# A change to a kernel

A Trainium2 kernel in raw Bass. Each change is traced through the code before it is run; then its result is given, and at the end why.

## The inputs

From the reference program:

~~~python
kernel_name = 'mk_xattn_ffn_d2_seqx_r4_af35d9'
~~~

The reference program's inputs, by name, type and shape:

~~~text
x: float32 [1, 2048, 256]
ctx_1024: float32 [1, 1601, 256]
mask_Bx1x1xS2_ff1: float32 [1, 1, 1, 1601]
mask_BxS2_bf0: bool [1, 1601]
L0_xattn_wq: float32 [256, 256]
L0_xattn_bq: float32 [256]
L0_xattn_wk: float32 [256, 256]
L0_xattn_bk: float32 [256]
L0_xattn_wv: float32 [256, 256]
L0_xattn_bv: float32 [256]
L0_xattn_wo: float32 [256, 256]
L0_xattn_bo: float32 [256]
L0_ffn_g_shared: float32 [256]
L0_ffn_W1_s: float32 [2, 256, 1024]
L0_ffn_b1_s: float32 [2, 1024]
L0_ffn_W2_s: float32 [2, 1024, 256]
L0_ffn_b2_s: float32 [2, 256]
L0_ffn_g_routed: float32 [256]
L0_ffn_W1_r: float32 [8, 256, 1024]
L0_ffn_b1_r: float32 [8, 1024]
L0_ffn_W2_r: float32 [8, 1024, 256]
L0_ffn_b2_r: float32 [8, 256]
L0_ffn_centroids: float32 [256, 8]
L1_xattn_Wq: float32 [256, 256]
L1_xattn_bq: float32 [256]
L1_xattn_Wk: float32 [256, 256]
L1_xattn_bk: float32 [256]
L1_xattn_Wv: float32 [256, 256]
L1_xattn_bv: float32 [256]
L1_xattn_Wo: float32 [256, 256]
L1_xattn_bo: float32 [256]
L1_ffn_theta: float32 [256, 256]
L1_ffn_phi: float32 [256, 256]
L1_ffn_theta_noise: float32 [256, 256]
L1_ffn_phi_noise: float32 [256, 256]
~~~

## The kernel

This version passes the check below. Parts that the changes do not touch are left out, as marked.

~~~python
import concourse.bass as bass
from concourse import mybir
from contextlib import ExitStack
F32 = mybir.dt.float32
BF16 = mybir.dt.bfloat16
F16 = mybir.dt.float16
F32R = mybir.dt.float32r
U8 = mybir.dt.uint8
ALU = mybir.AluOpType
ACT = mybir.ActivationFunctionType
AX = mybir.AxisListType
P = 128
S = 2048
KV = 1601
D = 256
DH = D // P
# ... lines 17 to 21 left out
CH = 512
NC = S // CH
TPC = CH // P
GROUP = 32
QH = P // GROUP
NQ = H // QH
UNITS = NC * NQ
PARTS = 2
PRODUCTS = ((0, 0), (0, 1), (1, 0))
HALF = P // 2
BLOCK_HEADS = P // HD
E_S, E_R = 2, 8
NE = E_S + E_R
HID = 1024
HT = HID // P
KCH = [(n, min(CH, KV - n)) for n in range(0, KV, CH)]
BCH = [(n, CH) for n in range(0, KV - CH, CH)] + [(KV - 66, 66)]
K_STACK = [0, 0, 1]
Q_STACK = [0, 1, 0]
SHIFT_ROW = HD * len(K_STACK)
MASK_ROW = SHIFT_ROW + PARTS
STACK = MASK_ROW + PARTS
WSCALE = 64.0
SAFE_SCORE = 68.0
LAMBDA = 3.0
# ... lines 47 to 52 stand in the diff
CUTS = NE * 4 * 2
CUTS_PER_UNIT = CUTS // UNITS
C_RING = 3
T = 256
MAX_STEPS = 2 * S // T + E_R - 1
SLOTS = (MAX_STEPS + 2) * T
FILLS = 10
WARM = 24
LN_EPS = 1e-5
RMS_EPS = float(2.0 ** -23)
ROUND = 1.5 * 2.0 ** 23
PAIRS = 2 * KT
S_RING = 3
P_RING = 3
Q_RING = 5
GATHERS = 2 * TPC
WAVE_AT = (2, 3, 5, 6, 8, 9)
TWO_PI = 6.283185307179586
class Core:
    pass
def m_of(t):
    return KLAST if t == KT - 1 else P
def side_pieces(layer):
    order = []
    for c in range(NC + 1):
        done, ahead = c >= 1, c + 1 < NC
        turns = [("turn", c + 1, 0), ("turn", c + 1, 1)] if ahead else []
        outs = [("out", c - 1, 0), ("out", c - 1, 1)] if done else []
        asked = [("query", c + 1, 0), ("query", c + 1, 1)] if ahead else []
        back = [("xturn", c - 1, 0), ("xturn", c - 1, 1)] if done else []
        if layer == 0:
            order += outs + turns + asked[:1] + back + asked[1:] + ([("logit", c - 1, 0)] if done else [])
        else:
            order += turns + outs if c >= 1 else outs + turns
            order += asked + back + ([("wave", c - 1, i) for i in range(TPC)] if done else [])
    return {name: n for n, name in enumerate(order)}
def attention(nc, g, layer):
    w = g.attn[layer]
    first = layer == 0
# ... lines 92 to 98 stand in the diff
        prob = sb("prob", [P, P_RING, QH, CH], F32)
        late_base = nc.sbuf_base
        late = sb("late", [P, 14 * CH], F32)
        xn = sb("xn", [P, TPC, D], F32)
        xpT = sb("xpT", [P, PARTS, DH, CH], F16)
        qparts = sb("qparts", [P, DH, PARTS, CH], F32R)
        scratch_base = nc.sbuf_base
        scratch = sb("scratch", [P, CH], F32)
        amat = nc.alloc_sbuf_tensor_at(f"amat_{layer}", [P, DH, P], F32R, offset=scratch_base)
        maskparts = nc.alloc_sbuf_tensor_at(f"maskparts_{layer}", [KT, PARTS, P], F32R, offset=scratch_base + DH * P * 4)
        wqp = sb("wqp", [P, PARTS, DH, D], F16)
        wo = sb("wo", [P, DH, D], F32)
        bo = sb("bo", [P, D], F32)
        bvp = sb("bvp", [P, DH], F32)
        bqk = sb("bqk", [P, 2, DH], F32)
        stats = sb("stats", [P, TPC, 6], F32)
        mv = sb("mv", [P, TPC, 2], F32)
        rstd = sb("rstd", [P, TPC], F32)
        ostats = sb("ostats", [P, TPC, 6], F32)
        omv = sb("omv", [P, TPC, 2], F32)
        ovar, orstd, orms, opow, oscale, ogrow, oshift = (
            sb(n, [P, TPC], F32) for n in ("ovar", "orstd", "orms", "opow", "oscale", "ogrow", "oshift"))
        maskt = sb("maskt", [KT, P], F32)
        masku8 = sb("masku8", [KT, P], U8)
        sizes = sb("sizes", [P, 4], F32)
# ... lines 124 to 139 left out
        wq = flat_prob[:, KT * D + 9 * D:KT * D + 11 * D].rearrange("p (c n) -> p c n", c=DH)
        if not first:
            wk, wv, wq = (g.pre[:, n:n + 2 * D].rearrange("p (c n) -> p c n", c=DH) for n in (0, 2 * D, 9 * D))
            bqrow = g.pre[0:1, 7 * D:9 * D].rearrange("p (b n) -> p b n", b=2)
        slow_kst = flat_prob[:, 0:KV + 1]
        slow_qst = flat_prob[:, KV + 1:KV + 1 + CH]
        M_LOADS = len(K_STACK)
        M_QLOADS = len(Q_STACK) + 1
        Q_LOADS = 2 * len(Q_STACK) + 2
        Q_FIRST = [QH * len(Q_STACK), *[2 * len(Q_STACK)] * (NQ - 1)]
        kparts = nc.alloc_sbuf_tensor_at(f"kparts_{layer}", [P, DH, PARTS, KV + 1], F32R, offset=late_base)
        zrow = late[0:2 * PARTS * H, 13 * CH:14 * CH]
        hpk = late[:, 0:2 * CH].rearrange("p (i s) -> p i s", i=2)
        osum = late[:, 2 * CH:3 * CH]
        spread = late[:, 3 * CH:4 * CH]
        square = [osum, spread]
        on = late[:, 4 * CH:6 * CH].rearrange("p (i d) -> p i d", d=D)
        if first:
            piece = [late[:, 6 * CH:7 * CH], late[:, 7 * CH:8 * CH], more[:, 0:CH]]
            halves = [h.bitcast(F16).rearrange("p (a n) -> p a n", a=2)
                      for h in (late[:, 8 * CH:9 * CH], late[:, 9 * CH:10 * CH], more[:, CH:2 * CH])]
            xhl = late[:, 10 * CH:12 * CH].bitcast(F16).rearrange("p (a h s) -> p a h s", a=2, h=DH)
            xrows = late[:, 12 * CH:14 * CH].bitcast(F16).rearrange("p (t a d) -> p t a d", t=TPC, a=2)
            zeros = late[:, 10 * CH:11 * CH]
        else:
# ... lines 165 to 171 stand in the diff
        pj = [score[1][:, 0, :], score[1][:, 1, :], score[2][:, 0, :]]
        nrm = score[2][:, 1, :]
        slow_score = [banks[:, 4 * i:4 * i + 4, :].rearrange("p b s -> p (b s)") for i in range(2)]
        tailbank = [score[0][:, 0, :], score[0][:, 1, :], score[1][:, 0, :], score[1][:, 1, :]]
        x_loaded = [sem(f"x_loaded{c}") for c in range(NC)]
        wq_loaded, wk_loaded, wv_loaded, wo_loaded = (sem(n) for n in ("wq_loaded", "wk_loaded", "wv_loaded", "wo_loaded"))
        ctx_loaded = [sem(f"ctx_loaded{n}") for n in range(len(KCH))]
        mask_loaded, zero_ready = sem("mask_loaded"), sem("zero_ready")
        prepared, sel_ready, v_cleared, mask_step, maskt_ready, heads_ready = (
            sem(n) for n in ("prepared", "sel_ready", "v_cleared", "mask_step", "maskt_ready", "heads_ready"))
        mask_stored, shift_stored, b_loaded, q_stored = (sem(n) for n in ("mask_stored", "shift_stored", "b_loaded", "q_stored"))
        kmask_loaded, shifts_loaded, m_shifted = sem("kmask_loaded"), sem("shifts_loaded"), sem("m_shifted")
        k_loaded = [sem(f"k_loaded{q}") for q in range(NQ)]
        q_loaded = [sem(f"q_loaded{b}") for b in range(Q_RING)]
        turned, untangled, projected, high_ready, k_split = (
            sem(n) for n in ("turned", "untangled", "projected", "high_ready", "k_split"))
        brow_ready, a_done, a_ready, product_ready, normed, sized = (
            sem(n) for n in ("brow_ready", "a_done", "a_ready", "product_ready", "normed", "sized"))
        widest_ready, flag_step, v_projected, v_ready = (
            sem(n) for n in ("widest_ready", "flag_step", "v_projected", "v_ready"))
        stat_step, var_ready, rstd_ready, xn_ready, q_split = (
            sem(n) for n in ("stat_step", "var_ready", "rstd_ready", "xn_ready", "q_split"))
        scores_done, exp_done, pv_done = sem("scores_done"), sem("exp_done"), sem("pv_done")
        bv_loaded, bo_loaded = sem("bv_loaded"), sem("bo_loaded")
        out_read, chain_step, hpk_done = sem("out_read"), sem("chain_step"), sem("hpk_done")
        side_done, side_free = sem("side_done"), sem("side_free")
# ... lines 198 to 202 left out
        if first:
            early_hidden, early_gelu, early_split = (sem(n) for n in ("early_hidden", "early_gelu", "early_split"))
# ... lines 205 to 219 left out
        m_gathered, m_mask, m_loaded, m_scored, m_topped, m_part, m_parts, m_stored, m_weight, m_step, m_kstored, m_qloaded = (
            sem(f"m_{n}") for n in ("gathered", "mask", "loaded", "scored", "topped", "part", "parts", "stored", "weight", "step", "kstored", "qloaded"))
        block = es.enter_context(nc.Block())
# ... lines 223 to 226 left out
        job = {name: n for n, name in enumerate(jobs)}
        highs = [j for j in jobs if j[0] != "y"]
        high = {name: n for n, name in enumerate(highs)}
# ... lines 230 to 235 left out
        def stack_rows(dram, part, quad, k0, k1):
            o, half = quad // 2, quad % 2
            rows = dram[part, o * P:(o + 1) * P, k0:k1]
# ... lines 239 to 243 left out
        def side_bank(name, c, i):
            u = unit_of(name, c, i)
            return outp[(u + 1) % 2] if u < UNITS else tailbank[at[name, c, i] % len(tailbank)]
# ... lines 247 to 251 left out
        def sides_before(u):
            return sum(unit_of(*name) < u for name in at)
# ... lines 254 to 274 left out
        def _(sp):
# ... lines 276 to 278 left out
            def store_queries(c, parts):
                for o in parts:
                    sp.wait_ge(side_free, at["query", c, o] + 1)
                    sp.dma_start(g.q_dram[:, o * P:(o + 1) * P, c * CH:(c + 1) * CH].rearrange("p r k -> r p k"),
                                 qparts[:, o, :, :].bitcast(F32)).then_inc(q_stored, 16)
            def load_queries(u):
# ... lines 285 to 287 left out
                for s, part in enumerate(Q_STACK):
                    rows = stack_rows(g.q_dram, part, quad, c * CH, (c + 1) * CH)
# ... lines 290 to 316 left out
            def store_operands(c):
                sp.wait_ge(side_free, at["xturn", c, 1] + 1)
# ... lines 319 to 328 left out
            def load_later_queries():
                for u in range(1, NQ):
                    for s, part in enumerate(Q_STACK):
                        rows = stack_rows(g.q_dram, part, u, 0, CH)
# ... lines 333 to 345 left out
            with nc.allow_non_contiguous_dma("bias columns"):
                for i, b in enumerate((w.bq, w.bk)):
# ... lines 348 to 393 left out
            with safe_is_off(sp):
# ... lines 395 to 407 left out
                with sp.Fori(0, DH) as o:
                    with sp.Fori(0, BLOCK_HEADS) as j:
                        h = o * BLOCK_HEADS + j
                        for s, p in enumerate(K_STACK):
                            rows = by_head(g.k_dram[p])[bass.ds(o, 1), bass.ds(j, 1)]
                            sp.dma_start(slow_kst[HD * s:HD * (s + 1), 0:KV], rows.rearrange("o j r k -> (o j r) k")).then_inc(m_loaded, 16)
                        with sp.Fori(0, NC) as c:
                            sp.wait_ge(m_topped, h * NT + c * TPC + 2)
                            for s, p in enumerate(Q_STACK):
# ... lines 417 to 485 left out
        def _(pool):
# ... lines 487 to 489 left out
            def load_projection():
# ... lines 491 to 495 left out
                with nc.allow_non_contiguous_dma("a bias per row of values"):
# ... lines 497 to 619 left out
        def _(act):
# ... lines 621 to 651 left out
            def values(t):
                m = m_of(t)
                act.wait_ge(v_projected, t + 1)
                for b in range(2):
                    src = outp[t % 2][0:m, 0:D].rearrange("p (i b j r) -> p b i j r", i=2, b=2, j=QH)[:, b]
                    dst = v[0:m, t, :, :, :].rearrange("p (i b) j n -> p b i j n", b=2)[:, b, :, :, HD * b:HD * (b + 1)]
                    ins = nc.scalar.activation(dst, src, ACT.Copy)
                    if b:
                        ins.then_inc(v_ready, 1)
# ... lines 661 to 677 left out
            if not first:
                for t in range(V_FIRST[layer]):
                    values(t)
# ... lines 681 to 684 left out
                for t in range(V_FIRST[layer], V_MORE[layer]):
                    values(t)
            for o in range(DH):
                high_part("q", o, 0)
            for t in range(V_MORE[layer], KT):
                values(t)
# ... lines 691 to 693 left out
            for u in range(UNITS):
                for n in range(PAIRS):
# ... lines 696 to 699 left out
                    nc.scalar.activation(prob[0:m, t % P_RING, 2 * (n % 2):2 * (n % 2) + 2, :],
                                         score[G % S_RING][0:m, :, :], ACT.Exp, scale=0.25 / WSCALE).then_inc(exp_done, 1)
            if first:
                act.wait_ge(g.b1_loaded, 16)
                nc.scalar.activation(g.b1[0:1, 1, 0:1], g.b1[0:1, 0, 0:1], ACT.Gelu)
                for k in range(EARLY * HT):
                    act.wait_ge(early_hidden, k + 1)
                    if k >= HB:
                        act.wait_ge(early_split, k - HB + 1)
                    for dst in (g.hid[:, k % HB, :], g.hh[:, k // HT, k % HT, :]):
                        nc.scalar.activation(dst, banks[:, HB + k % HB, :], ACT.Gelu, bias=g.b1[:, 0, k % HT:k % HT + 1],
                                             scale=1.0 / WSCALE).then_inc(early_gelu, 1)
            if not first:
# ... lines 713 to 718 left out
                for h in range(DH):
                    act.wait_ge(side_done, at["xturn", c, h] + 1)
                    nc.scalar.activation(xpT[:, 0, h, :], side_bank("xturn", c, h), ACT.Copy).then_inc(tail_high, 1)
                for i in range(TPC):
                    act.wait_ge(side_done, at["wave", c, i] + 1)
# ... lines 724 to 730 left out
        def _(dve):
# ... lines 732 to 846 left out
            for _, o, n in bounds:
# ... lines 848 to 855 left out
            with safe_is_off(dve):
                nc.vector.memset(g.marker[:], 0.0).then_inc(m_split, DH)
                for c in range(1, NC):
# ... lines 859 to 868 left out
                    for h in range(DH):
                        n = DH * (c - 1) + h + 1
                        dve.wait_ge(m_turned, n)
                        nc.vector.tensor_copy(xpT[:, 0, h, :], banks[:, h, :]).then_inc(m_high, 1)
                        dve.wait_ge(m_high, n)
                        nc.vector.tensor_tensor(xpT[:, 1, h, :], banks[:, h, :], xpT[:, 0, h, :], ALU.subtract).then_inc(m_copied, 1)
# ... lines 875 to 877 left out
                    for o in range(DH):
                        n = DH * (c - 1) + o + 1
                        dve.wait_ge(m_query, n)
                        nc.vector.tensor_scalar(qparts[:, o, 0, :], banks[:, DH + o, :], bqk[:, 0, o:o + 1], None, ALU.add).then_inc(m_step, 1)
                        dve.wait_ge(m_step, n)
                        nc.vector.scalar_tensor_tensor(qparts[:, o, 1, :], banks[:, DH + o, :], bqk[:, 0, o:o + 1],
# ... lines 884 to 901 left out
            def take(name, c, i):
                dve.wait_ge(side_done, at[name, c, i] + 1)
# ... lines 904 to 923 left out
            def cut(k):
                e, q, _ = piece_of(k)
# ... lines 926 to 938 left out
            def split_turned(bank, parts, h):
# ... lines 940 to 942 left out
                nc.vector.tensor_tensor(parts[:, 1, h, :], bank, parts[:, 0, h, :], ALU.subtract).then_inc(side_free, 1)
            def split_early(a, b):
                if first:
                    for k in range(a, b):
                        dve.wait_ge(early_gelu, 2 * k + 2)
                        nc.vector.tensor_tensor(g.hl[:, k // HT, k % HT, :], g.hid[:, k % HB, :], g.hh[:, k // HT, k % HT, :],
                                                ALU.subtract).then_inc(early_split, 1)
            def untangle(c, h):
                split_turned(take("turn", c, h), xpT, h)
            def split_query(c, o):
# ... lines 953 to 958 left out
                nc.vector.scalar_tensor_tensor(qparts[:, o, 1, :], bank, bqk[:, 0, o:o + 1], qparts[:, o, 0, :].bitcast(F32),
                                               ALU.add, ALU.subtract).then_inc(side_free, 1)
            def add_projection(c, i):
# ... lines 962 to 964 left out
                nc.vector.tensor_tensor(g.x[:, t:t + 2, :], g.x[:, t:t + 2, :], bank.rearrange("p (t d) -> p t d", d=D),
                                        ALU.add).then_inc(side_free, 1)
                dve.wait_ge(side_free, at["out", c, i] + 1)
# ... lines 968 to 975 left out
            def out_normalise(c):
# ... lines 977 to 984 left out
                for i, t in enumerate(tiles):
# ... lines 986 to 989 left out
            def add_norm(c):
                if first:
                    dve.wait_ge(oscale_step, 2 * c + 2)
                    dve.wait_ge(on_ready, TPC * (c + 1))
                    for i, t in enumerate(range(c * TPC, (c + 1) * TPC)):
# ... lines 995 to 1002 left out
            def take_logits(c):
# ... lines 1004 to 1006 left out
                nc.vector.tensor_copy(logit[:], bank[:, 0:TPC * 2 * E_R].rearrange("p (t e) -> p t e", t=TPC)).then_inc(side_free, 1)
                dve.wait_ge(side_free, at["logit", c, 0] + 1)
# ... lines 1009 to 1011 left out
            def take_wave(c, i):
# ... lines 1013 to 1019 left out
                nc.vector.tensor_tensor(spread, spread, bank, ALU.mult).then_inc(side_free, 1)
                dve.wait_ge(side_free, at["wave", c, i] + 1)
# ... lines 1022 to 1157 left out
            def take_last_turned(h):
                dve.wait_ge(tail_high, h + 1)
                nc.vector.tensor_tensor(xpT[:, 1, h, :], side_bank("xturn", NC - 1, h), xpT[:, 0, h, :], ALU.subtract).then_inc(side_free, 1)
# ... lines 1161 to 1175 left out
            split_early(0, HB)
# ... lines 1177 to 1179 left out
            split_early(HB, 2 * HB)
            out_normalise(c)
            split_early(2 * HB, 3 * HB)
# ... lines 1183 to 1186 left out
            split_early(3 * HB, EARLY * HT)
        @block.tensor
        def _(pe):
# ... lines 1190 to 1225 left out
            def query_products(bank, o, halves_of):
                for c in halves_of:
                    for k, (a, b) in enumerate(PRODUCTS):
# ... lines 1229 to 1282 left out
            if not first:
                for t in range(V_FIRST[layer]):
                    project_values(t)
                turn_x()
                for t in range(V_FIRST[layer], V_MORE[layer]):
# ... lines 1288 to 1297 left out
            rest = range(V_MORE[layer], KT)
            for i, (_, o, n) in enumerate(bounds):
# ... lines 1300 to 1305 left out
            with safe_is_off(pe):
                pe.wait_ge(v_ready, KT)
                with pe.Fori(1, NC) as c:
                    pe.wait_ge(m_xn, c * TPC)
                    for h in range(DH):
                        for i in range(TPC):
                            last = nc.tensor.transpose(banks[:, h, i * P:(i + 1) * P], xn[:, i, h * P:(h + 1) * P], g.ident[:])
# ... lines 1313 to 1315 left out
                    for o in range(DH):
                        query_products(banks[:, DH + o, :], o, range(DH)).then_inc(m_query, 1)
# ... lines 1318 to 1330 left out
            def scores(G):
                u, n = G // PAIRS, G % PAIRS
                q, t, m = u % NQ, n // 2, m_of(n // 2)
                if G >= S_RING:
                    pe.wait_ge(exp_done, G - S_RING + 1)
# ... lines 1336 to 1339 left out
                for a in range(2):
                    stack = slice(HALF * a, HALF * a + STACK)
                    last = nc.tensor.matmul(score[G % S_RING][0:m, a, :], kst[stack, 2 * q + n % 2, t * P:t * P + m].bitcast(F32R),
# ... lines 1343 to 1345 left out
            def outputs(u, t):
                m = m_of(t)
                if t == 0:
                    if u >= 2:
                        pe.wait_ge(out_read, u - 1)
                    if sides_before(u):
                        pe.wait_ge(side_free, sides_before(u))
# ... lines 1353 to 1358 left out
            def begin(name, c, i):
                u, n = unit_of(name, c, i), at[name, c, i]
                if u < UNITS:
                    if u:
                        pe.wait_ge(out_read, u)
                    if n:
                        pe.wait_ge(side_free, n)
                else:
                    pe.wait_ge(exp_done, UNITS * PAIRS)
                    pe.wait_ge(side_free, n - len(tailbank) + 1)
# ... lines 1369 to 1386 left out
            def query(c, o, k):
                if k == 0:
                    begin("query", c, o)
                    pe.wait_ge(side_free, at["turn", c, 1] + 1)
# ... lines 1391 to 1393 left out
            def logits(c):
                bank = begin("logit", c, 0)
                pe.wait_ge(cent_step, 4)
                pe.wait_ge(side_free, at["xturn", c, 1] + 1)
# ... lines 1398 to 1403 left out
            def wave(c, i, h):
                if h == 0:
                    begin("wave", c, i)
                    pe.wait_ge(side_free, at["xturn", c, 1] + 1)
                for k, (a, b) in enumerate(PRODUCTS):
# ... lines 1409 to 1415 left out
            for G in range(S_RING):
                scores(G)
            for u in range(UNITS):
                c, q = u // NQ, u % NQ
                for t in range(KT):
                    for G in (2 * (u * KT + t) + S_RING, 2 * (u * KT + t) + S_RING + 1):
# ... lines 1422 to 1442 left out
                        if t in (5, 7):
                            turn_tokens("xturn", c - 1, (t - 5) // 2, on)
                        if not first and t in (9, 10):
                            wave(c - 1, 0, t - 9)
                    if done and q == 3:
                        if first and t == 6:
                            logits(c - 1)
                        if not first and t in WAVE_AT:
                            wave(c - 1, 1 + WAVE_AT.index(t) // DH, WAVE_AT.index(t) % DH)
            def hidden_ahead(a, b):
                for k in range(a, b if first else a):
                    if k == 0:
                        pe.wait_ge(exp_done, UNITS * PAIRS)
                        pe.wait_ge(side_free, sides_before(UNITS))
                        pe.wait_ge(g.w0_loaded, 16)
                    if k % HT == 0:
                        pe.wait_ge(g.x_loaded[k // HT], 16)
                    if k == HB - 1:
                        pe.wait_ge(out_read, UNITS)
                    if k >= HB:
                        pe.wait_ge(early_gelu, 2 * (k - HB + 1))
                    n = 0
                    for part, x in PRODUCTS:
                        for d in range(DH):
                            last = nc.tensor.matmul(banks[:, HB + k % HB, :], g.w[0][:, d, part, k % HT * P:(k % HT + 1) * P],
# ... lines 1468 to 1473 stand in the diff
                for n in range(2):
                    project_out(c, i, n)
            hidden_ahead(6, 12)
# ... lines 1477 to 1486 stand in the diff
                        wave(c, i, h)
def experts(nc, g):
    UNITS = E_S * NC
    C1 = 6.28125
    C2 = 0.0019350051879882812
    C3 = TWO_PI - C1 - C2
    PI_IN = 3.1415925
    SUB = T // P
    ROUTE_AT = 3
    LAG = 4
    SCATTERS = 2
# ... lines 1498 to 1504 stand in the diff
        noise = sb("noise", [P, DH, 2, D], F32)
        angle = sb("angle", [P, DH, 2, D], F32)
        turns = sb("turns", [P, DH, 2, D], F32)
        xs = sb("xs", [P, SUB, 2 * D], F16)
        before = sb("before", [P, (g.pre_at - nc.sbuf_base) // 4], F32)
        kept = sb("kept", [P, 11 * D], F32)
        rows = sb("rows", [P, NT, 2, D], F16)
        lower = sb("lower", [P, E_R, E_R], F32)
        earlier = sb("earlier", [P, P], F32)
        every = sb("every", [P, P], F32)
        ident16 = sb("ident16", [P, P], F16)
        steps = sb("steps", [1, E_R + 1], mybir.dt.int32)
        spare = sb("spare", [P, 2 * PIECE + 5 * NT * E_R + NT + 6 * E_R], F32)
        b2 = sb("b2", [P, 2, D], F32)
        outb = sb("outb", [P, 2, D], F32)
        xsT = sb("xsT", [P, 2 * DH, T], F16)
        ys = sb("ys", [P, SUB, D], F32)
        equal, above = (spare[:, i * PIECE:(i + 1) * PIECE].rearrange("p (t e f) -> p t e f", e=E_R, f=E_R) for i in range(2))
        small = 2 * PIECE
        rank = spare[:, small:small + NT * E_R].rearrange("p (t e) -> p t e", e=E_R)
        pick, run = (spare[:, n:n + 2 * NT * E_R].rearrange("p (k t e) -> p k t e", k=2, e=E_R)
                     for n in (small + NT * E_R, small + 3 * NT * E_R))
        small += 5 * NT * E_R
        total = spare[:, small:small + NT]
        counts = spare[:, small + NT:small + NT + E_R]
        steps_of = spare[:, small + NT + E_R:small + NT + 4 * E_R].rearrange("p (a e) -> p a e", a=3)
# ... lines 1531 to 1538 stand in the diff
            sem(n) for n in ("rows_loaded0", "shared_loaded", "angle_loaded", "angle_step", "tables"))
        w_loaded = [sem(f"w_loaded{b}") for b in range(2)]
        small_loaded = [sem(f"small_loaded{b}") for b in range(2)]
        route_step, counts_ready, taken_done, taken_read, routed = (
            sem(n) for n in ("route_step", "counts_ready", "taken_done", "taken_read", "routed"))
        hidden_done, gelu_done, hid_free = sem("hidden_done"), sem("gelu_done"), sem("hid_free")
        out_done, out_free, out_step = sem("out_done"), sem("out_free"), sem("out_step")
        rows_scattered = [sem(f"rows_scattered{i}") for i in range(SCATTERS)]
        result_stored, rows_loaded, rows_turned, rows_ready = (
            sem("result_stored"), sem("rows_loaded"), sem("rows_turned"), sem("rows_ready"))
        exp_done, sines_ready, sines_split = sem("exp_done"), sem("sines_ready"), sem("sines_split")
        step_done, ys_ready = sem("step_done"), sem("ys_ready")
        block = es.enter_context(nc.Block())
        def small_of(b):
            return 64 - 16 * (b == 0)
        def first_step(eng, e):
            return eng.value_load(steps[0:1, bass.ds(e, 1)], min_val=0, max_val=MAX_STEPS)
        def all_scattered(eng):
            for i in range(SCATTERS):
                eng.wait_ge(rows_scattered[i], 16 * len(range(i, 2 * NT, SCATTERS)))
        def w1_part(b, part, d, h):
            return w[b][:, d, part, h * P:(h + 1) * P]
        def w2_part(b, part, h):
            return w[b][:, DH + h // 4, part, (h % 4) * D:(h % 4 + 1) * D]
        @block.sync
        def _(sp):
# ... lines 1565 to 1577 left out
            for i, (a, b) in enumerate(((g.theta, g.theta_noise), (g.phi, g.phi_noise))):
# ... lines 1579 to 1600 left out
        def _(pool):
# ... lines 1602 to 1620 left out
        def _(act):
            def gelu(b, i, h, k, width):
                act.wait_ge(hidden_done, k + 1)
                act.wait_ge(hid_free, k + 1)
                for dst in (hid[:, h % HB, 0:width], hh[:, i, h, 0:width]):
                    nc.scalar.activation(dst, hp[h % HB][:, 0:width], ACT.Gelu, bias=b1[:, b, h:h + 1],
                                         scale=1.0 / WSCALE).then_inc(gelu_done, 1)
            nc.scalar.activation(g.gate[:], g.gate[:], ACT.Exp, scale=-1.0 / WSCALE).then_inc(exp_done, 1)
            for n in range(EARLY, UNITS):
                if n // NC == 1:
                    act.wait_ge(small_loaded[1], 32)
                for h in range(HT):
                    gelu(n // NC, n % 2, h, (n - EARLY) * HT + h, CH)
# ... lines 1634 to 1643 left out
            with act.Fori(0, E_R // 2) as turn:
                for b in range(2):
                    with act.Fori(first_step(act, turn * 2 + b), first_step(act, turn * 2 + (b + 1))) as step:
                        act.wait_ge(small_loaded[b], turn * 32 + small_of(b))
                        for h in range(HT):
                            gelu(b, 0, h, step * HT + (SH + h), T)
# ... lines 1650 to 1652 left out
            act.wait_ge(rows_loaded, first_step(act, E_R) * 16 + 32)
            nc.scalar.activation(marker[:], marker[:], ACT.Copy)
        @block.vector
        def _(dve):
            def wave_angles():
                cosines = angle[:, :, 0, :]
                dve.wait_ge(angle_loaded, 64)
                nc.vector.tensor_tensor(angle[:], angle[:], noise[:], ALU.add).then_inc(angle_step, 1)
                dve.wait_ge(angle_step, 1)
                nc.vector.tensor_scalar(turns[:], angle[:], 1.0 / TWO_PI, ROUND, ALU.mult, ALU.add).then_inc(angle_step, 1)
                dve.wait_ge(angle_step, 2)
                nc.vector.tensor_scalar_sub(turns[:], turns[:], ROUND).then_inc(angle_step, 1)
                dve.wait_ge(angle_step, 3)
                for n, part in enumerate((C1, C2, C3)):
                    nc.vector.scalar_tensor_tensor(angle[:], turns[:], -part, angle[:], ALU.mult, ALU.add).then_inc(angle_step, 1)
                    dve.wait_ge(angle_step, 4 + n)
                nc.vector.tensor_scalar(angle[:], angle[:], PI_IN, -PI_IN, ALU.min, ALU.max).then_inc(angle_step, 1)
                dve.wait_ge(angle_step, 7)
                nc.vector.scalar_tensor_tensor(cosines, cosines, -1.0, cosines, ALU.mult, ALU.min).then_inc(angle_step, 1)
                dve.wait_ge(angle_step, 8)
                nc.vector.tensor_scalar_add(cosines, cosines, TWO_PI / 4).then_inc(angle_step, 1)
            def split(i, h, k, width):
                dve.wait_ge(gelu_done, k * 2 + 2)
                nc.vector.tensor_tensor(hl[:, i, h, 0:width], hid[:, h % HB, 0:width], hh[:, i, h, 0:width], ALU.subtract).then_inc(hid_free, 1)
            def add_outputs(n):
                b, c = n // NC, n % NC
# ... lines 1679 to 1685 stand in the diff
            chain = [0]
            def link(instruction):
                chain[0] += 1
                instruction.then_inc(route_step, 1)
                dve.wait_ge(route_step, chain[0])
            def rank_experts():
                full = [P, NT, E_R, E_R]
                gate = g.gate
                dve.wait_ge(exp_done, 1)
                dve.wait_ge(tables, 5)
                other, own = gate[:].unsqueeze(2).broadcast_to(full), gate[:].unsqueeze(3).broadcast_to(full)
                link(nc.vector.tensor_scalar_add(rank, gate[:], 1.0))
                link(nc.vector.reciprocal(gate[:], rank))
                link(nc.vector.tensor_tensor(equal, other, own, ALU.is_equal))
                link(nc.vector.tensor_tensor(equal, equal, lower[:].unsqueeze(1).broadcast_to(full), ALU.mult))
                link(nc.vector.tensor_tensor(above, other, own, ALU.is_gt))
                link(nc.vector.tensor_tensor(above, above, equal, ALU.add))
                link(nc.vector.reduce_sum(rank, above, AX.X))
                link(nc.vector.reduce_sum(total, gate[:], AX.X))
                link(nc.vector.reciprocal(total, total))
                link(nc.vector.tensor_tensor(gate[:], gate[:], total.unsqueeze(2).broadcast_to([P, NT, E_R]), ALU.mult))
            def pick_experts():
                for k in range(2):
                    link(nc.vector.tensor_scalar(pick[:, k], rank, float(k), None, ALU.is_equal))
                    link(nc.vector.tensor_tensor(run[:, 0], pick[:, k], g.gate[:], ALU.mult))
                    link(nc.vector.reduce_sum(g.weight[:, k, :], run[:, 0], AX.X))
# ... lines 1712 to 1740 left out
            nc.vector.memset(marker[:], 0.0).then_inc(hid_free, HB)
# ... lines 1742 to 1745 left out
            for n in range(UNITS):
                if n % NC == 0:
                    dve.wait_ge(small_loaded[n // NC], 16 if n == 0 else 32)
                if EARLY <= n + 1 < UNITS:
                    for h in range(HT):
                        split((n + 1) % 2, h, (n + 1 - EARLY) * HT + h, CH)
# ... lines 1752 to 1758 left out
            with dve.Fori(0, E_R // 2) as turn:
                for b in range(2):
                    with dve.Fori(first_step(dve, turn * 2 + b), first_step(dve, turn * 2 + (b + 1))) as step:
                        dve.wait_ge(small_loaded[b], turn * 32 + small_of(b))
                        for h in range(HT):
                            split(0, h, step * HT + (SH + h), T)
# ... lines 1765 to 1768 left out
                                                           ALU.mult, ALU.add).then_inc(ys_ready, 1)
            waves = angle[:].rearrange("p c a n -> p c (a n)")
            dve.wait_ge(sines_ready, 1)
            nc.vector.tensor_scalar_mul(g.wave[:, 0], waves, WSCALE).then_inc(sines_split, 1)
            dve.wait_ge(sines_split, 1)
            nc.vector.scalar_tensor_tensor(g.wave[:, 1], waves, WSCALE, g.wave[:, 0], ALU.mult, ALU.subtract).then_inc(sines_split, 1)
            dve.wait_ge(result_stored, first_step(dve, E_R) * 16 + 16)
            nc.vector.memset(outb[:, 0, :], 0.0)
        @block.tensor
        def _(pe):
            def hidden_layer(n):
                b, c = n // NC, n % NC
                if b == 0 and c < NC - 1:
                    pe.wait_ge(g.x_loaded[c], 16)
                for h in range(HT):
                    m = (n - EARLY) * HT + h
                    if m >= HB:
                        pe.wait_ge(gelu_done, 2 * (m - HB + 1))
                    k = 0
                    for part, x in ((0, 0), (0, 1), (1, 0)):
                        for d in range(DH):
                            last = nc.tensor.matmul(hp[h % HB][:], w1_part(b, part, d, h), xhl[:, c, x, d, :],
                                                    start=(k == 0), stop=(k == 3 * DH - 1))
                            k += 1
                    last.then_inc(hidden_done, 1)
            def output_layer(n):
# ... lines 1795 to 1801 stand in the diff
                    for h in range(HT):
                        hs = slice(i * P, (i + 1) * P)
                        for k, (a, part) in enumerate(((hh, 0), (hh, 1), (hl, 0))):
                            last = nc.tensor.matmul(op[i][:, 0:D], a[:, n % 2, h, hs], w2_part(b, part, h),
                                                    start=(h == 0 and k == 0), stop=(h == HT - 1 and k == 2))
                    last.then_inc(out_done, 1)
            for n in range(UNITS):
                if EARLY <= n + 1 < UNITS:
                    if n + 1 == NC:
                        pe.wait_ge(shared_loaded, 16)
                    hidden_layer(n + 1)
                if n == ROUTE_AT:
                    pe.wait_ge(tables, 5)
                    pe.wait_ge(counts_ready, 1)
                    pe.wait_ge(out_free, n * TPC + TPC)
                    nc.tensor.matmul(takenp[:, 0, :], earlier[:], counts, start=True, stop=True).then_inc(taken_done, 1)
                    nc.tensor.matmul(takenp[:, 1, :], every[:], counts, start=True, stop=True).then_inc(taken_done, 1)
                output_layer(n)
            pe.wait_ge(out_free, E_S * NT + TPC)
            def turn_rows(step):
                pe.wait_ge(rows_loaded, step * 16 + 16)
                for i in range(SUB):
                    for q in range(2 * DH):
                        last = nc.tensor.transpose(rowsT[:, q, i * P:(i + 1) * P], xs[:, i, q * P:(q + 1) * P], ident16[:])
                last.then_inc(rows_turned, 1)
            def step_hidden(b, step, h):
                pe.wait_ge(gelu_done, step * (2 * HT) + 2 * (SH + h - HB + 1))
                k = 0
                for part, x in ((0, 0), (0, 1), (1, 0)):
                    for d in range(DH):
                        last = nc.tensor.matmul(hp[h % HB][:, 0:T], w1_part(b, part, d, h), xsT[:, x * DH + d, :],
# ... lines 1833 to 1835 left out
            def step_output(b, step, h):
                pe.wait_ge(hid_free, step * HT + (SH + HB + h + 1))
                if h == 0:
                    pe.wait_ge(ys_ready, step * SUB + SUB)
                for i in range(SUB):
                    for k, (a, part) in enumerate(((hh, 0), (hh, 1), (hl, 0))):
                        last = nc.tensor.matmul(op[i][:, 0:D], a[:, 0, h, i * P:(i + 1) * P], w2_part(b, part, h),
                                                start=(h == 0 and k == 0), stop=(h == HT - 1 and k == 2))
                if h == HT - 1:
# ... lines 1845 to 1847 left out
            with pe.Fori(0, E_R // 2) as turn:
                for b in range(2):
                    with pe.Fori(first_step(pe, turn * 2 + b), first_step(pe, turn * 2 + (b + 1))) as step:
                        pe.wait_ge(w_loaded[b], turn * 16 + 16)
                        pe.wait_ge(rows_ready, step + 1)
                        for h in range(HT):
# ... lines 1854 to 1857 left out
                        for h in range(HT - LAG, HT):
                            step_output(b, step, h)
def program(nc, a, out):
# ... lines 1861 to 1863 left out
    g.mask1 = a["mask_BxS2_bf0"]
    g.attn = []
    for layer, names in enumerate((("wq", "wk", "wv", "wo"), ("Wq", "Wk", "Wv", "Wo"))):
        w = Core()
        w.wq, w.wk, w.wv, w.wo = (a[f"L{layer}_xattn_{n}"] for n in names)
        w.bq, w.bk, w.bv, w.bo = (a[f"L{layer}_xattn_{n}"] for n in ("bq", "bk", "bv", "bo"))
        g.attn.append(w)
    g.g_shared, g.g_routed, g.centroids = a["L0_ffn_g_shared"], a["L0_ffn_g_routed"], a["L0_ffn_centroids"]
    g.w1_s, g.b1_s, g.w2_s, g.b2_s = (a[f"L0_ffn_{n}_s"] for n in ("W1", "b1", "W2", "b2"))
    g.w1_r, g.b1_r, g.w2_r, g.b2_r = (a[f"L0_ffn_{n}_r"] for n in ("W1", "b1", "W2", "b2"))
    g.theta, g.phi, g.theta_noise, g.phi_noise = (a[f"L1_ffn_{n}"] for n in ("theta", "phi", "theta_noise", "phi_noise"))
    g.out = out[0]
    g.k_dram = nc.dram_tensor("k_parts", [PARTS, D, KV], F32).ap()
    g.q_dram = nc.dram_tensor("q_parts", [PARTS, D, S], F32).ap()
    g.shift_dram = nc.dram_tensor("shift_parts", [2 * PARTS, H, S], F32).ap()
    g.mask_dram = nc.dram_tensor("mask_parts", [2 * PARTS, KV], F32).ap()
    g.w_dram = nc.dram_tensor("weight_parts", [NE, 4, P, 2 * PIECE], F16).ap()
    g.x_dram = nc.dram_tensor("x_parts", [NC, P, 2 * DH * CH], F16).ap()
    g.rows_dram = nc.dram_tensor("row_parts", [S, 2 * D], F16).ap()
    g.slot_dram = nc.dram_tensor("slot_rows", [SLOTS, 2 * D], F16).ap()
    g.result_dram = nc.dram_tensor("slot_results", [MAX_STEPS * T, D], F32).ap()
    g.w1_of = lambda e: g.w1_s[e - E_R] if e >= E_R else g.w1_r[e]
    g.w2_of = lambda e: g.w2_s[e - E_R] if e >= E_R else g.w2_r[e]
    with ExitStack() as es:
        sb = lambda name, shape, dt: es.enter_context(nc.sbuf_tensor(name, shape, dt))
# ... lines 1889 to 1894 stand in the diff
        g.expo = sb("expo", [P, TPC], F32)
        g.lane = sb("lane", [P, QH], F32)
        g.lanes = sb("lanes", [P, 2], F32)
        g.marker = sb("marker", [1, 1], F32)
        g.safe = sb("safe", [1, 1], mybir.dt.int32)
        g.x = sb("x", [P, NT, D], F32)
        g.ctxT = sb("ctxT", [P, DH, KV], F32)
        g.weight = sb("weight", [P, 2, NT], F32)
        g.slot = sb("slot", [P, 2, NT], mybir.dt.uint32)
        g.gate = sb("gate", [P, NT, E_R], F32)
        g.cent = sb("cent", [P, DH, E_R], F32)
        zone_base = nc.sbuf_base
        g.zone = sb("zone", [P, Q_RING * 2 * CH], F32)
        base = nc.sbuf_base + PARTS * DH * 2 * D * 2
        over = lambda name, shape, dt, at: nc.alloc_sbuf_tensor_at(name, shape, dt, offset=base + at)
        wide, pairs = 4 * 2 * PIECE * 2, (H // 2 - 2) * (KV + 1) * 4 - PARTS * DH * 2 * D * 2
        g.w = [over("w0", [P, 4, 2, PIECE], F16, 0),
               nc.alloc_sbuf_tensor_at("w1", [P, 4, 2, PIECE], F16, offset=zone_base + 2 * CH * 4)]
        g.xhl = over("xhl", [P, NC, 2, DH, CH], F16, wide)
        g.b1 = over("b1", [P, 2, HT], F32, wide + NC * 2 * DH * CH * 2)
        pairs = -(-pairs // 64) * 64
        g.hid = over("hid", [P, HB, CH], F32, pairs)
        g.hh = over("hh", [P, 2, HT, CH], F16, pairs + HB * CH * 4)
        g.hl = over("hl", [P, 2, HT, CH], F16, pairs + HB * CH * 4 + 2 * HT * CH * 2)
        g.held = pairs + HB * CH * 4 + 2 * 2 * HT * CH * 2
# ... lines 1920 to 1933 left out
def lane_by_lane(w):
    return w.reshape(*w.shape[:-1], DH, BLOCK_HEADS, HD).swapaxes(-1, -2).reshape(w.shape)
def kernel(**inputs):
# ... lines 1937 to 1941 left out
    for name in INPUTS:
# ... lines 1943 to 1945 left out
        aps[name] = nc.dram_tensor(f"in_{name}", v.shape, mybir.dt.from_np(v.dtype), kind="ExternalInput").ap()
# ... lines 1947 to 1950 left out
~~~

## The check

Each version is built for the chip and then run in the instruction-level simulator with its race detector on. The run must end, and the outputs must be finite and agree with the reference within bounds. A version can fail by a data race, a semaphore race, a deadlock, NaN or inf, wrong values, a read of memory that it has not written, or a refusal by the build. The simulator fills memory that was never written with NaN and refuses most reads of bytes that still belong to an earlier tile.

## Change 1, to the kernel above

~~~diff
--- before.py
+++ after.py
@@ -47,6 +47,7 @@
 PIECE = DH * HID // 2
 HPIECE = PIECE // 2
 EARLY = 2
+AHEAD = 1
 HB = 4
 V_FIRST = (0, 9)
 V_MORE = (0, 11)
@@ -92,7 +93,6 @@
     at = side_pieces(layer)
     with ExitStack() as es:
         sb = lambda name, shape, dt: es.enter_context(nc.sbuf_tensor(f"{name}_{layer}", shape, dt))
-        ps = lambda name, shape: es.enter_context(nc.psum_tensor(f"{name}_{layer}", shape, F32))
         sem = lambda name: nc.alloc_semaphore(name=f"{name}_{layer}")
         kst = sb("kst", [P, H // 2, KV + 1], F32)
         v = sb("v", [P, KT, NQ, QH, GROUP], F32)
@@ -165,7 +165,7 @@
             power = late[:, 6 * CH:14 * CH].rearrange("p (t d) -> p t d", d=D)
             back0 = qparts[:].bitcast(F32).rearrange("p o r (n d) -> p (o r n) d", d=D)
             back = g.ctxT[:].rearrange("p h k -> p (h k)")[:, 0:GATHERS * D].rearrange("p (n d) -> p n d", d=D)
-        banks = ps("banks", [P, 2 * S_RING + 2, CH])
+        banks = g.banks
         score = [banks[:, 2 * i:2 * i + 2, :] for i in range(S_RING)]
         outp = [banks[:, 2 * S_RING + i, :] for i in range(2)]
         turn = [score[0][:, 0, :], score[0][:, 1, :]]
@@ -1468,6 +1468,14 @@
                                                     g.xhl[:, k // HT, x, d, :], start=(n == 0), stop=(n == 3 * DH - 1))
                             n += 1
                     last.then_inc(early_hidden, 1)
+            def output_ahead(i):
+                pe.wait_ge(early_split, HT)
+                pe.wait_ge(side_free, max(n + 1 for n in at.values() if n % len(tailbank) == i))
+                for h in range(HT):
+                    for k, (a, part) in enumerate(((g.hh, 0), (g.hh, 1), (g.hl, 0))):
+                        nc.tensor.matmul(tailbank[i][:, 0:D], a[:, 0, h, i * P:(i + 1) * P],
+                                         g.w[0][:, DH + h // 4, part, (h % 4) * D:(h % 4 + 1) * D],
+                                         start=(h == 0 and k == 0), stop=(h == HT - 1 and k == 2))
             c = NC - 1
             hidden_ahead(0, 6)
             for i in range(DH):
@@ -1477,10 +1485,12 @@
             pe.wait_ge(on_ready, TPC * NC)
             for h in range(DH):
                 turn_tokens("xturn", c, h, on)
-            hidden_ahead(12, 14)
+            hidden_ahead(12, 15)
             if first:
                 logits(c)
-                hidden_ahead(14, EARLY * HT)
+                hidden_ahead(15, EARLY * HT)
+                for i in range(AHEAD):
+                    output_ahead(i)
             else:
                 for i in range(TPC):
                     for h in range(DH):
@@ -1498,7 +1508,6 @@
     SH = (UNITS - EARLY) * HT
     with ExitStack() as es:
         sb = lambda name, shape, dt: es.enter_context(nc.sbuf_tensor(f"{name}_d", shape, dt))
-        ps = lambda name, shape: es.enter_context(nc.psum_tensor(f"{name}_d", shape, F32))
         sem = lambda name: es.enter_context(nc.semaphore(f"{name}_d"))
         held = sb("held", [P, g.held // 4], F32)
         w, xhl, b1, hid, hh, hl = g.w, g.xhl, g.b1, g.hid, g.hh, g.hl
@@ -1531,8 +1540,8 @@
         taken = spare[:, small + NT + 4 * E_R:small + NT + 6 * E_R].rearrange("p (a e) -> p a e", a=2)
         marker = sb("marker", [1, 1], F32)
         stored_credit = sb("stored_credit", [1, 1], F32)
-        op = [ps(f"op{i}", [P, CH]) for i in range(TPC)]
-        hp = [ps(f"hp{i}", [P, CH]) for i in range(HB)]
+        op = [g.banks[:, i, :] for i in range(TPC)]
+        hp = [g.banks[:, HB + i, :] for i in range(HB)]
         takenp = op[TPC - 1][:, D:D + 2 * E_R].rearrange("p (a e) -> p a e", a=2)
         rowsT = op[SUB][:].bitcast(F16).rearrange("p (q n) -> p q n", n=T)
         rows_loaded0, shared_loaded, angle_loaded, angle_step, tables = (
@@ -1679,7 +1688,8 @@
                 for i in range(TPC):
                     t = c * TPC + i
                     k = n * TPC + i
-                    dve.wait_ge(out_done, k + 1)
+                    if k >= AHEAD:
+                        dve.wait_ge(out_done, k + 1 - AHEAD)
                     nc.vector.scalar_tensor_tensor(outb[:, i % 2, :], op[i][:, 0:D], 1.0 / WSCALE, b2[:, b, :], ALU.mult, ALU.add).then_inc(out_step, 1)
                     dve.wait_ge(out_step, k + 1)
                     nc.vector.tensor_tensor(g.x[:, t, :], outb[:, i % 2, :], g.x[:, t, :], ALU.add).then_inc(out_free, 1)
@@ -1795,7 +1805,7 @@
                 b = n // NC
                 if n >= EARLY:
                     pe.wait_ge(hid_free, (n + 1 - EARLY) * HT + HB)
-                for i in range(TPC):
+                for i in range(0 if n else AHEAD, TPC):
                     pe.wait_ge(out_free, n * TPC + (i + 1))
                     if n == ROUTE_AT and i == TPC - 1:
                         pe.wait_ge(taken_read, 1)
@@ -1889,6 +1899,7 @@
         g.slots_filled, g.w0_loaded, g.cent_loaded, g.b1_loaded, g.pre_loaded = (
             es.enter_context(nc.semaphore(n)) for n in ("slots_filled", "w0_loaded", "cent_loaded", "b1_loaded", "pre_loaded"))
         g.x_loaded = [es.enter_context(nc.semaphore(f"operands_loaded{c}")) for c in range(NC - 1)]
+        g.banks = es.enter_context(nc.psum_tensor("banks", [P, 2 * S_RING + 2, CH], F32))
         g.ident = sb("ident", [P, P], F32)
         g.headsel = sb("headsel", [P, GROUP], BF16)
         g.ownhead = sb("ownhead", [P, P], F32)
~~~

### Trace

1. Hunks, in order.
 - `AHEAD = 1`: a new module constant.
 - Attention drops its `ps` helper, and `banks = g.banks`.
 - New `output_ahead(i)` on PE: waits on `early_split` and `side_free`, then 24 matmuls into `tailbank[i][:, 0:D]`, with no increment.
 - Tail order: `hidden_ahead(12, 15)`, `logits(c)`, `hidden_ahead(15, 16)`, then `output_ahead(0)`, in layer 0 only.
 - Experts drop `ps`; `op[i]` becomes bank i and `hp[i]` becomes bank 4+i of `g.banks`.
 - `add_outputs` on DVE: `out_done` is waited only for k >= 1, at k+1-1.
 - `output_layer` on PE: the n=0 loop starts at i=1.
 - Program: `g.banks` is [P, 8, 512] fp32 in PSUM.

2. PSUM space and shapes. `2 * S_RING + 2` is 8, so `g.banks` takes 8 × 2048 B = 16384 B per partition, which is all of PSUM. Before, each attention layer took the same amount and the experts took 4+4 banks. Both old helpers are gone, and no printed line still calls `ps`. Slicing with an integer gives [P, 512]. `rowsT = op[SUB][:].bitcast(F16)` is then 1024 fp16 columns, split as 4 × 256, in bank 2. The code already bitcasts slices this way, as in `late[:, 10 * CH:12 * CH].bitcast(F16)`. Each op and hp tile still occupies exactly one bank, so no matmul crosses a bank.

3. Does the new matmul land where the experts read? `tailbank[0]` is `score[0][:, 0, :]`, which is `banks[:, 0, :]`; `op[0]` is `g.banks[:, 0, :]`. The columns are 0:256 in both. The operands match `output_layer(0)` at i=0: `a[:, 0, h, 0:128]`, and W2 as `g.w[0][:, DH + h // 4, part, (h % 4) * D:...]`, the same expression as `w2_part(0, part, h)`. The products and their order are equal, and all operands are fp16 in SBUF.

4. Are hh and hl of chunk 0 complete? `pe.wait_ge(early_split, HT)` asks for 8. Split k waits for `early_gelu` 2k+2, so both gelu writes of tile k precede it. Splits 0..7 write `g.hl[:, 0, 0..7]`, and their gelus write `g.hh[:, 0, 0..7]`. Act may still be writing tiles 8..15, but those go to index 1 of hh and DVE's to index 1 of hl. The read is covered.

5. Is W2 in SBUF? PE waited on `pe.wait_ge(g.w0_loaded, 16)` at k == 0 of `hidden_ahead`. Sixteen is one DMA's completion. The load itself is left out, so whether it carries all four rows of `g.w[0]` is not printed. The experts' `output_layer(0)` has no weight wait before reading W2 either, and the program names no other semaphore for w0.

6. Could bank 0 still be in use by an earlier occupant? Number the layer 0 pieces: c=0 gives 4 (0..3), c=1 gives 9 (4..12), c=2 gives 9 (13..21), c=3 gives 5 (22..26), c=4 gives 5 (27..31). The last five are out 27 and 28, xturn 29 and 30, logit 31. Modulo 4 their banks are 3, 0, 1, 2, 3. The largest n with n % 4 == 0 is 28, so the wait is `side_free` >= 29. Piece 28 is `("out", 3, 1)`, and its bank read carries that increment: `ALU.add).then_inc(side_free, 1)`. The scores that used bank 0 ended before `pe.wait_ge(exp_done, UNITS * PAIRS)`. DVE may still be reading bank 3 for the logit, a different bank, and Act reads banks 4..7. The Trainium skill's collision rule is per bank and quadrant, and no two engines meet in bank 0.

7. Does the moved tile 14 deadlock? `hidden_ahead` for k=14 waits for `early_gelu` 2*(14-3) = 22, so gelus 0..10. Gelu 10 waits for `early_split` 7. DVE performs splits 0..11 in calls that precede `split_early(3 * HB, EARLY * HT)`, and those through 2*HB already stand before `out_normalise(c)`. Thus k=14 needs nothing from `logits(c)`. Tile 15 waits for 24, and gelu 11 needs split 8, the first of `split_early(2 * HB, 3 * HB)`. That call follows `out_normalise(c)`, whose inputs are the projections issued before `hidden_ahead(6, 12)`. DVE's last four splits follow left-out lines, and PE issues logits without depending on them. Finally `output_ahead` needs `early_split` 8 and piece 28, both earlier than the logit. No cycle appears in the printed waits.

8. Accumulation bits. The first matmul has `start` at h=0, k=0, which clears the bits of bank 0 and overwrites; the next 23 add. No PE instruction targets bank 0 between them and the experts' read: `hidden_layer(1)` is skipped for n=0, as EARLY is 2, `hidden_layer(2)` writes banks 4..7, `output_layer(0)` starts with bank 1, and `takenp` is in bank 3. The first rewrite of bank 0 is n=1, i=0, waiting `out_free` >= 5. With the TPC starting credits implied by `E_S * NT + TPC`, that is exactly the add of k=0.

9. What orders the last matmul before DVE's k=0 read? `add_outputs(0)` skips `out_done` at k=0, and the matmul increments nothing, so in the printed code the end of attention's block and the start of the experts' block stand between. Is that a completion boundary? The printed code already depends on it: splits 12..15 write `g.hl`, no printed wait sees their `early_split` increments, and experts' PE reads that hl in `output_layer(1)` with only credits (`n >= EARLY` is false). So the boundary has to cover finished engine work, not mere dispatch. The Trainium skill says a drain waits for the engine to be idle; it does not say what a Block emits, so this rests on the existing dependence.

10. Count `out_done`. n=0 gives 3 increments (i=1,2,3), later units 4 each: 31 in all. DVE at k=1 waits for 1, which is bank 1; at k=4 it waits for 4, which is n=1, i=0; at k=31 it waits for 31. The pairing is exact. `out_free` still rises once per k, so n=0, i=1 waits 2, `ROUTE_AT` waits 16, and the final `E_S * NT + TPC` = 36 is still reached.

11. Does any other wait use the absolute `out_done` count? If one asked for 32, it would never be met. The printed parts show none. Routed steps have `step_done` and `ys_ready` as separate semaphores. The waits that release w buffers on sp are left out, as are lines 1765 to 1768, so this remains the open place.

12. Layer 1 takes the `else` branch and issues no `output_ahead`; `hidden_ahead` loops over an empty range there. Its first bank use follows the experts' block boundary, like layer 0's handoff.

13. Weighing: every printed wait closes. The riskiest access is DVE's unguarded read of `op[0]` at k=0, closed by the block boundary; the clearing of bank 0 is closed by `side_free` >= 29. The remaining risk is a hidden `out_done` total. The forecast is that the version will pass.

Verdict before the run: it passes the check (chance of passing: 82 in 100).

### Result

The version passed the check.

## Why change 1 passed

A near version read memory that it had not written, or went out of bounds:

~~~text
RuntimeError: Attempt to read data for psum tensor op0_d (id: 2) accessed memory that's potentially conflicting with
  - banks_0 (line 96, 
~~~

From that version to this one:

~~~diff
--- before.py
+++ after.py
@@ -94,5 +94,4 @@
     with ExitStack() as es:
         sb = lambda name, shape, dt: es.enter_context(nc.sbuf_tensor(f"{name}_{layer}", shape, dt))
-        ps = lambda name, shape: es.enter_context(nc.psum_tensor(f"{name}_{layer}", shape, F32))
         sem = lambda name: nc.alloc_semaphore(name=f"{name}_{layer}")
         kst = sb("kst", [P, H // 2, KV + 1], F32)
@@ -167,5 +166,5 @@
             back0 = qparts[:].bitcast(F32).rearrange("p o r (n d) -> p (o r n) d", d=D)
             back = g.ctxT[:].rearrange("p h k -> p (h k)")[:, 0:GATHERS * D].rearrange("p (n d) -> p n d", d=D)
-        banks = ps("banks", [P, 2 * S_RING + 2, CH])
+        banks = g.banks
         score = [banks[:, 2 * i:2 * i + 2, :] for i in range(S_RING)]
         outp = [banks[:, 2 * S_RING + i, :] for i in range(2)]
@@ -1510,5 +1509,4 @@
     with ExitStack() as es:
         sb = lambda name, shape, dt: es.enter_context(nc.sbuf_tensor(f"{name}_d", shape, dt))
-        ps = lambda name, shape: es.enter_context(nc.psum_tensor(f"{name}_d", shape, F32))
         sem = lambda name: es.enter_context(nc.semaphore(f"{name}_d"))
         held = sb("held", [P, g.held // 4], F32)
@@ -1543,6 +1541,6 @@
         marker = sb("marker", [1, 1], F32)
         stored_credit = sb("stored_credit", [1, 1], F32)
-        op = [ps(f"op{i}", [P, CH]) for i in range(TPC)]
-        hp = [ps(f"hp{i}", [P, CH]) for i in range(HB)]
+        op = [g.banks[:, i, :] for i in range(TPC)]
+        hp = [g.banks[:, HB + i, :] for i in range(HB)]
         takenp = op[TPC - 1][:, D:D + 2 * E_R].rearrange("p (a e) -> p a e", a=2)
         rowsT = op[SUB][:].bitcast(F16).rearrange("p (q n) -> p q n", n=T)
@@ -1902,4 +1900,5 @@
             es.enter_context(nc.semaphore(n)) for n in ("slots_filled", "w0_loaded", "cent_loaded", "b1_loaded", "pre_loaded"))
         g.x_loaded = [es.enter_context(nc.semaphore(f"operands_loaded{c}")) for c in range(NC - 1)]
+        g.banks = es.enter_context(nc.psum_tensor("banks", [P, 2 * S_RING + 2, CH], F32))
         g.ident = sb("ident", [P, P], F32)
         g.headsel = sb("headsel", [P, GROUP], BF16)
~~~

The easiest place to break was the handoff of one partial result across two kernel phases. `output_ahead(0)` writes `tailbank[0][:, 0:D]` in layer 0, and the experts' DVE reads those values as `op[0][:, 0:D]` at k=0. No expert matmul rewrites them first, because `output_layer(0)` starts at `AHEAD`.

The rule, from the check's text and the message, is that the simulator refuses most reads of bytes that still belong to an earlier tensor. In the near version attention allocated `ps("banks", ...)` and the experts allocated `ps(f"op{i}", ...)`. The message names a read of `op0_d` that conflicts with `banks_0`; the reader is likely the k=0 `scalar_tensor_tensor`. The bytes were written as `banks_0`, and a read of them under the new tensor's name was refused as a conflict.

Here `g.banks` is allocated once in `program`, `banks = g.banks` serves attention, and `op = [g.banks[:, i, :] for i in range(TPC)]` serves the experts. Writer and reader are then one tensor, bank 0.

The Trainium skill's PSUM page says that the `has_written` bits belong to physical PSUM and that tensors aliasing a bank share them, so the near version's refusal is likely the checker's alone; not run on a chip. The order of the read after the last matmul, with no `out_done` wait at k=0, rests on the block boundary, whose code is not printed.

The trace in hindsight. The forecast was right, but its reasons missed the main risk. Step 3 matched bank and columns, and step 2 counted space; neither asked which tensor owns the bytes, the near version's fault.

Step 7 is false in "needs split 8, the first of `split_early(2 * HB, 3 * HB)`": gelu 11 waits for a count of 11-4+1 = 8, met by index 7, the last of `split_early(HB, 2 * HB)`. No cycle follows either way.

Step 9 is false in "with only credits": `output_layer(1)` waits `out_free` 5 to 8, so beyond the four credits it needs the adds k=0 to 3, as step 8 itself counts. Its proof of the boundary is thus weaker than stated.

Steps 5 and 11 rested on left-out lines; the pass settles both doubts, and the boundary, for the simulator only.

To carry over. When a result is left in PSUM by one phase and read in a later one, check that both phases reach it through the same allocated tensor, besides matching bank, columns and order.
